# A change to a kernel

A Trainium2 kernel in raw Bass. Each change is traced through the code before it is run; then its result is given, and at the end why.

## The inputs

The reference program's inputs, by name, type and shape:

~~~text
x: float32 [1354, 256]
adj: float32 [1354, 1354]
L0_gnn_Wq: float32 [256, 256]
L0_gnn_bq: float32 [256]
L0_gnn_Wk: float32 [256, 256]
L0_gnn_bk: float32 [256]
L0_gnn_Wv: float32 [256, 256]
L0_gnn_bv: float32 [256]
L1_gnn_W_sa: float32 [256, 256]
L1_gnn_a_sa: float32 [1, 512]
L1_gnn_W_gcnb: float32 [256, 256]
L1_gnn_b_gcnb: float32 [256]
L1_gnn_Wa: float32 [1, 512]
L1_gnn_ba: float32 [1]
L1_gnn_Wb: float32 [1, 512]
L1_gnn_bb: float32 [1]
L2_gnn_W: float32 [256, 256]
L2_gnn_b: float32 [256]
L3_gnn_W: float32 [256, 256]
L3_gnn_U: float32 [256, 256]
~~~

## The kernel

This version passes the check below. Parts that the changes do not touch are left out, as marked.

~~~python
from contextlib import ExitStack
import concourse.bass as bass
from concourse import mybir
ALU = mybir.AluOpType
ACT = mybir.ActivationFunctionType
AX_X = mybir.AxisListType.X
F32 = mybir.dt.float32
F32R = mybir.dt.float32r
BF16 = mybir.dt.bfloat16
P = 128
N = 1354
D = 256
C = D // P
NB = -(-N // P)
LAST = N - (NB - 1) * P
W = D + 2
WA = D + 4
BANK = 512
PER = BANK // P
NG = -(-NB // PER)
TWICE = 52
# ... lines 22 to 28 stand in the diff
SLOTS = 15
SLOTS3 = 18
LAG3 = 15
RING = 3
# ... lines 33 to 37 left out
FAR = 1e30
TINY = 2.0 ** -60
# ... lines 40 to 47 stand in the diff
    return range(g * PER, min((g + 1) * PER, NB))
def last_of(g):
# ... lines 50 to 66 left out
        self.scores, self.shifts, self.moved, self.values, self.sums = scores, shifts, moved, values, sums
B0 = Banks([0, 1], [2, 3], [7, 3], [6, 5], [4, 5, 6, 7])
B3 = Banks([4, 5], [6, 7], [6, 7], [1, 2], [0, 1, 2, 3])
# ... lines 70 to 74 left out
XB_BANKS, XA_BANKS = [4, 5, 6, 7], [0, 1, 2, 3]
# ... lines 76 to 85 left out
def graph_layers_kernel(nc, x, adjT, wq, wk, wvT, wsa, wgcn, w2, w3, w3T, u3T, asa, cols, rws, eye, out):
    with ExitStack() as ctx:
        def sb(name, shape, dt=F32, home=ctx):
            return home.enter_context(nc.sbuf_tensor(name, shape, dt))
        def sem(name):
            return ctx.enter_context(nc.semaphore(name))
        def sems(name, n):
            return [sem(f"{name}{k}") for k in range(n)]
        def f(ap):
            return ap.bitcast(F32)
        x_sb = sb("x_sb", [P, NB, D])
        adjT_sb = sb("adjT_sb", [P, NB, N])
# ... lines 98 to 103 left out
        h_mid = sb("h_mid", [P, NB, C, P])
        with ExitStack() as early:
            p_hi, p_lo = sb("p_hi", [P, RING, BANK], F32R, early), sb("p_lo", [P, RING, BANK], F32R, early)
        more = sb("more", [P, 2 * RING, BANK])
        v_hi, v_lo = sb("v_hi", [P, NB, W], F32R), sb("v_lo", [P, NB, W], F32R)
# ... lines 109 to 113 left out
        s_sb = sb("s_sb", [P, SLOTS, BANK])
        with ExitStack() as early:
            m_masks = sb("m_masks", [P, 2, BANK], F32R, early)
        m_sb = sb("m_sb", [P, 2, BANK])
# ... lines 118 to 124 left out
        raw_a, raw_b = sb("raw_a", [P, C, WA]), sb("raw_b", [P, C, W])
# ... lines 126 to 128 left out
        w_lo = sb("w_lo", [P, RING, BANK], F32R)
        rows_sb = sb("rows_sb", [P, 3 * D + 2])
        cols_sb = sb("cols_sb", [P, 6, C])
        ident = sb("ident", [P, P])
        z_buf = sb("z_buf", [P, 4, D])
# ... lines 134 to 141 left out
        tail_lo = sb("tail_lo", [P, 1, W], F32R)
# ... lines 143 to 146 left out
        sx = sb("sx", [P, NB, 4])
        minus_r, e_left = sb("minus_r", [P, NB]), sb("e_left", [P, NB])
# ... lines 149 to 153 left out
        sal = sb("sal", [P, NB])
        deg = sb("deg", [P, NB])
# ... lines 156 to 162 stand in the diff
        def staged(k):
            return s_sb[:, k, :].rearrange("p (c n) -> p c n", c=C)
        totals = [t[:, :, :].rearrange("p c n -> p (c n)")[:, 0:BANK] for t in (raw_a, raw_b)]
        w_full = [t.rearrange("p b d -> p (b d)") for t in (z_buf[:, 0:2, :], z_buf[:, 2:4, :], asa_sb[:, :, :])]
        wq_sb = staged(11)
        wk_sb = s_sb[:, 12:14, :].rearrange("p k n -> p (k n)")[:, 0:C * (D + 1)].rearrange("p (c n) -> p c n", c=C)
        bq_rep = s_sb[:, 14, 0:C * P].rearrange("p (c n) -> p c n", c=C)
        left = s_sb[:, 0:3, :]
        t2 = s_sb[:, 3:7, :].rearrange("p (u h) (b d) -> p u (h b) d", u=2, d=D)
        w2_hi, w2_lo = [w_lo[:, k, :].rearrange("p (c n) -> p c n", c=C) for k in (2, 1)]
        bv_row, b2_row, g_row = rows_sb[:, 0:D], rows_sb[:, D:2 * D], rows_sb[:, 2 * D:]
        bq_col, bk_col = cols_sb[:, 0, :], cols_sb[:, 1, :]
        def slot(n):
# ... lines 176 to 204 stand in the diff
        def mask_tile(n):
            if n < 2:
                t = mid_hi[:, (n + 3) * BANK:(n + 4) * BANK]
# ... lines 208 to 211 left out
            elif n < 8:
                t = mid_hi[:, (n - 5) * BANK:(n - 4) * BANK]
            elif n < 10:
                t = s_masks[:, n - 1, :]
            elif n < 13:
                k = (0, 1280, 2304)[n - 10]
                t = mid_lo[:, k:k + BANK]
            elif n < 19 or n == NT - 1:
                t = (p_hi if n < 16 or n == NT - 1 else p_lo)[:, (n - 13) % RING if n < 19 else 0, :]
# ... lines 221 to 224 left out
            return t[0:rows(n % NB), 0:CW[n // NB]]
        def y_part(t, gi, m):
            return t[:, m, gi * BANK:gi * BANK + CW[gi]]
        def out2_part(b):
            return ps[0:rows(b), P2_BANKS[b], 0:D]
# ... lines 230 to 236 stand in the diff
        def turned(b, layer):
            return ps[:, TURNED[layer][b], 0:D].rearrange("p (c n) -> p c n", c=C)
# ... lines 239 to 242 left out
        cols_in, ident_in, w_in, wv_in, lw_in, row_in = (sem(n) for n in ("cols_in", "ident_in", "w_in", "wv_in", "lw_in",
                                                                          "row_in"))
        wsa_in, wg_in, w2_in, w3_in, asa_in = (sem(n) for n in ("wsa_in", "wg_in", "w2_in", "w3_in", "asa_in"))
        x_in, a_in = sems("x_in", NG), sems("a_in", 6)
        out_sent, pads_set, prep_v = sem("out_sent"), sem("pads_set"), sem("prep_v")
        gq_mm, col_mm, uw_mm, gram_mm = (sem(n) for n in ("gq_mm", "col_mm", "uw_mm", "gram_mm"))
        col_set, uw_set, gram_set, wlr_set, wext_set = (
            sem(n) for n in ("col_set", "uw_set", "gram_set", "wlr_set", "wext_set"))
        whi, wlo = sems("whi", 5), sems("wlo", 5)
        st, mv, veps, rstd, ln = (sem(n) for n in ("st", "mv", "veps", "rstd", "ln"))
        zd, zt, hhi, hlo, h_set = (sem(n) for n in ("zd", "zt", "hhi", "hlo", "h_set"))
        x_add = sems("x_add", 4)
        t_mm, t_hi, t_lo = sems("t_mm", 2), sems("t_hi", 2), sems("t_lo", 2)
        v_mm, vhi, vlo = sems("v_mm", 2), sems("vhi", 2), sem("vlo")
        s_mm, s_add, s_max, s_sub = sems("s_mm", 2), sems("s_add", 2), sems("s_max", 2), sems("s_sub", 2)
        mt_mm, mx_red, mx_sum, mx_set, mb_mm = (sems("mt_mm", 2), sems("mx_red", 2), sem("mx_sum"), sems("mx_set", 2),
                                                sems("mb_mm", 2))
        phi, pf, plo, agg = sem("phi"), sems("pf", 2), sem("plo"), sems("agg", 2)
        bv_add, rinv_set = sem("bv_add"), sems("rinv_set", 2)
        idle_set, r_set = sem("idle_set"), sem("r_set")
        nz_set, nz_sum, rdeg_set = sem("nz_set"), sem("nz_sum"), sem("rdeg_set")
        g_mm, ghi, glo, h_mm, h1hi, h1lo, sx_set = (
            sem(n) for n in ("g_mm", "ghi", "glo", "h_mm", "h1hi", "h1lo", "sx_set"))
        left_mm, left_set, row_hi, row_lo = (sem(n) for n in ("left_mm", "left_set", "row_hi", "row_lo"))
        right_set, el_set, el_eps = sem("right_set"), sem("el_set"), sem("el_eps")
        ahi, alo, alo_odd, xb_mm, xa_mm = sem("ahi"), sem("alo"), sem("alo_odd"), sem("xb_mm"), sem("xa_mm")
        masked, ramp_done, e_hi, e_f, e_lo = (sem(n) for n in ("masked", "ramp_done", "e_hi", "e_f", "e_lo"))
        zz_set, zz_max, t2_set, ez_set, ral_set, t2_scaled = (
            sem(n) for n in ("zz_set", "zz_max", "t2_set", "ez_set", "ral_set", "t2_scaled"))
        share_step, joined, th_set = (sem(n) for n in ("share_step", "joined", "th_set"))
# ... lines 273 to 279 stand in the diff
            if value > 0:
                eng.wait_ge(s, value)
# ... lines 282 to 286 left out
        def h_done(eng, layer, count):
            if layer in (0, 3):
                wait(eng, hlo, (NB if layer else 0) + count)
            else:
                wait(eng, h_set, count)
        def products(eng, out_ap, lhs, rhs, first, last):
            eng.matmul(out_ap, lhs[0], rhs[0], start=first, stop=False)
            eng.matmul(out_ap, lhs[0], rhs[1], start=False, stop=False)
            return eng.matmul(out_ap, lhs[1], rhs[0], start=False, stop=last)
        block = ctx.enter_context(nc.Block())
        @block.sync
        def _(sp):
# ... lines 299 to 303 left out
            def adj_part(gi, j0, j1, signal):
                at_ = slice(gi * BANK, gi * BANK + CW[gi])
# ... lines 306 to 320 left out
            sp.dma_start(rows_sb[:, :], rws.partition_broadcast(P)).then_inc(row_in, 16)
            weight(raw_a[:, :, 0:D], wsa, wsa_in)
            sp.dma_start(asa_sb[:, :, :], asa.partition_broadcast(P)).then_inc(asa_in, 16)
# ... lines 324 to 327 left out
            sp.wait_ge(wlo[1], 1)
            weight(raw_b[:, :, 0:D], wgcn, wg_in)
            sp.wait_ge(glo, NB)
            sp.dma_start(f(g[0][LAST:KEYS, NB - 1, :]), f(tail_lo[ONCE:LAST, 0, :])).then_inc(g_fill, 16)
# ... lines 332 to 348 stand in the diff
            sp.wait_ge(out_sent, 16 * NB)
        @block.gpsimd
        def _(pool):
            pool.memset(x_sb[64:P, NB - 1, :], 0.0).then_inc(pads_set, 1)
# ... lines 353 to 360 stand in the diff
                ins = pool.tensor_tensor(mr_all[:, b0:b1, 1], mr_all[:, b0:b1, 1], mhalf[:, 0:1].broadcast_to((P, b1 - b0)),
                                         ALU.pow)
                if layer == gi == 0:
                    ins.then_inc(ln, 1)
                    return
                ins.then_inc(rstd, 1)
                pool.wait_ge(rstd, NG * layer + gi)
                pool.tensor_tensor(mr_all[:, b0:b1, 0], mr_all[:, b0:b1, 0], mr_all[:, b0:b1, 1],
                                   ALU.mult).then_inc(ln, 1)
            def add_bv(b):
                pool.wait_ge(zd, b + 1)
                pool.tensor_tensor(x_sb[0:rows(b), b, :], x_sb[0:rows(b), b, :], bv_row[0:rows(b), :],
                                   ALU.add).then_inc(bv_add, 1)
# ... lines 374 to 414 left out
            for k in range(LEAD, NT + LEAD):
                if k + 1 < NT and (k + 1) % 2:
                    adj_lo(k + 1)
                if k == 26:
                    norm(2, 0)
                if k == 36:
                    norm(2, 1)
            def plus_eye(b):
                r, n = rows(b), (b // PER) * NB + b
# ... lines 424 to 438 stand in the diff
                pool.wait_ge(pf[1], n + 1)
                pool.wait_ge(phi, NT + n - 2)
                wait(pool, w_copied, n - 2)
                pool.tensor_tensor(full3(n), slot3(n), adj_tile(n), ALU.mult).then_inc(w_set, 1)
            def add_total(n):
                gi, j = n // NB, n % NB
                pool.wait_ge(pf[1], n + 1)
                r = totals[gi % 2][0:rows(j), 0:CW[gi]]
                if j == 1:
                    wait(pool, tot_mm, gi - 1)
                    pool.tensor_tensor(r, slot3(n - 1), slot3(n), ALU.add).then_inc(tot_add, 1)
                elif j > 1:
                    pool.wait_ge(tot_add, 10 * gi + j - 1)
                    pool.tensor_tensor(r, r, slot3(n)[0:rows(j), :], ALU.add).then_inc(tot_add, 1)
# ... lines 453 to 457 left out
        def _(act):
            def split(k, dst, src, scale=1.0):
                act.activation(dst, src, ACT.Copy, scale=scale).then_inc(whi[k], 1)
            def z(b, layer):
                act.wait_ge(ln, NG * layer + b // PER + 1)
                wait(act, zt, turns_before(layer) + b - 3)
                act.activation(z_buf[:, b % 4, :], x_sb[:, b, :], ACT.Identity, bias=mr_all[:, b, 0:1],
                               scale=mr_all[:, b, 1:2]).then_inc(zd, 1)
            def h_full(b):
# ... lines 467 to 473 stand in the diff
                act.activation(z_buf[:, b % 4, :], x_sb[:, b, :], ACT.Identity, bias=mr_all[:, b, 0:1],
                               scale=mr_all[:, b, 1:2]).then_inc(zd, 1)
            def h2_hi(b):
# ... lines 477 to 479 left out
                act.activation(g[0][0:r, b, 0:D], x_sb[0:r, b, :], ACT.Relu, bias=mr_all[0:r, b, 0:1],
# ... lines 481 to 487 stand in the diff
                    dst = tT[0][:, m, gi * BANK:gi * BANK + CW[gi]]
                    act.wait_ge(t_mm[a], 2 * gi + m + 1)
                    if a:
                        act.activation(dst, ps[:, bank, 0:CW[gi]], ACT.Copy, scale=TINY).then_inc(t_hi[a], 1)
                    else:
                        act.activation(dst, ps[:, bank, 0:CW[gi]], ACT.Identity, bias=bqk[:, m:m + 1]).then_inc(t_hi[a], 1)
            def values(b, a):
                bank = (B3 if a else B0).values[b % 2]
# ... lines 496 to 498 left out
                dst = (g[0] if a else v_hi)[0:rows(b), b, 0:D]
                if a == 0:
                    act.activation(r_all[0:rows(b), b:b + 1], ps[0:rows(b), bank, D:D + 1], ACT.Identity,
                                   bias=bqc[0:rows(b), 0:1]).then_inc(r_set, 1)
# ... lines 503 to 520 left out
            def g_hi(b):
                act.wait_ge(g_mm, b + 1)
                bank = item_bank("g", b)
                if b == NB - 1:
                    act.wait_ge(row_lo, 2)
                    act.activation(g[1][0:LAST, b, :], ps[0:LAST, bank, 0:W], ACT.Copy).then_inc(ghi, 1)
                act.activation(g[0][0:rows(b), b, :], ps[0:rows(b), bank, 0:W], ACT.Copy).then_inc(ghi, 1)
            def g_row_hi():
                act.wait_ge(row_in, 16)
                act.wait_ge(s_mm[0], NT)
                act.activation(g[0][96:P, NB - 1, :], g_row[96:P, :], ACT.Copy).then_inc(row_hi, 1)
# ... lines 532 to 538 stand in the diff
                act.wait_ge(left_mm, gi + 1)
                act.wait_ge(plo, 2 * SLOTS + gi + 1)
                bank = item_bank("left", gi)
                act.activation(left[:, gi, 0:CW[gi]], ps[:, bank, 0:CW[gi]], ACT.Copy).then_inc(left_set, 1)
                b0, b1 = blocks(gi)[0], last_of(gi)
                act.wait_ge(sx_set, b1)
                act.activation(e_left[:, b0:b1], sx[:, b0:b1, 1], ACT.Exp, scale=SLOPE).then_inc(el_set, 1)
# ... lines 546 to 548 left out
            act.activation(wk_sb[:, :, D:D + 1], bk_col.unsqueeze(2), ACT.Copy).then_inc(col_set, 1)
# ... lines 550 to 608 left out
            def adj_hi(n):
# ... lines 610 to 612 left out
                act.activation(at[0][:, n % RING, 0:CW[n // NB]], adj_rows(n, P), ACT.Copy).then_inc(ahi, 1)
                if n % NB == NB - 1:
                    act.activation(shifted(at[1], n), adj_rows(n, ONCE), ACT.Copy).then_inc(twice_set, 1)
            def exp1(n):
                act.wait_ge(ramp_done, n + 1)
# ... lines 618 to 629 stand in the diff
                    if gi == 2:
                        act.wait_ge(x_add[1], b % PER + 1)
                    act.activation(t2[0:rows(b), gi % 2, b % PER, :], ps[0:rows(b), XB_BANKS[b % PER], 0:D],
                                   ACT.Copy).then_inc(t2_set, 1)
# ... lines 634 to 637 left out
            def scale_b(gi):
                act.wait_ge(ral_set, 2 * gi + 2)
                for b in blocks(gi):
                    u, r = t2[0:rows(b), gi % 2, b % PER, :], rows(b)
                    act.wait_ge(t2_set, b + 1)
                    act.activation(u, u, ACT.Copy, scale=ral[0:r, b, 1:2]).then_inc(t2_scaled, 1)
# ... lines 644 to 746 left out
            def exp3(n):
                act.wait_ge(s_sub[1], n + 1)
                act.activation(slot3(n), slot3(n), ACT.Exp, scale=-1.0 / TINY).then_inc(pf[1], 1)
            def w_hi(n):
                w_done(act, n)
                wait(act, agg[1], n - 2)
                act.activation(ring(p_lo, n), full3(n), ACT.Copy).then_inc(phi, 1)
# ... lines 754 to 762 stand in the diff
            values(9, 1)
            exp3(1)
# ... lines 765 to 775 left out
        def _(dve):
            def split_lo(k, dst, src, hi, scale=None, count=1):
# ... lines 778 to 780 left out
                else:
                    dve.scalar_tensor_tensor(out=dst, in0=src, scalar=scale, in1=f(hi), op0=ALU.mult,
                                             op1=ALU.subtract).then_inc(wlo[k], 1)
# ... lines 784 to 788 left out
            def aggr(b, layer):
                dve.wait_ge(st, NB * layer + b + 1)
                dve.bn_aggr(mr_all[:, b, :], x_stats[:, b, :]).then_inc(mv, 1)
                if b + 1 == last_of(b // PER):
                    g0 = b // PER * PER
                    dve.wait_ge(mv, NB * layer + b + 1)
                    dve.tensor_scalar(mr_all[:, g0:b + 1, 0], mr_all[:, g0:b + 1, 0], -1.0, None, ALU.mult)
                    dve.tensor_scalar(mr_all[:, g0:b + 1, 1], mr_all[:, g0:b + 1, 1], EPS, None, ALU.add).then_inc(veps, 1)
# ... lines 797 to 803 stand in the diff
                    bank = (T3_BANKS[gi] if a else B0.moved)[m]
                    at_ = slice(gi * BANK, gi * BANK + CW[gi])
                    dve.wait_ge(t_hi[a], 2 * gi + m + 1)
                    if a:
                        dve.scalar_tensor_tensor(out=tT[1][:, m, at_], in0=ps[:, bank, 0:CW[gi]], scalar=TINY,
                                                 in1=f(tT[0][:, m, at_]), op0=ALU.mult, op1=ALU.subtract).then_inc(
                                                     t_lo[a], 1)
                    else:
                        dve.scalar_tensor_tensor(out=tT[1][:, m, at_], in0=ps[:, bank, 0:CW[gi]], scalar=bqk[:, m:m + 1],
                                                 in1=f(tT[0][:, m, at_]), op0=ALU.add, op1=ALU.subtract).then_inc(
# ... lines 814 to 818 left out
            def add(n):
# ... lines 820 to 827 left out
            def top(gi, a, op):
                k = len(blocks(gi))
                bank = (B3 if a else B0).shifts[gi % 2]
# ... lines 831 to 834 left out
                if a == 0:
# ... lines 836 to 838 left out
                    dve.tensor_tensor(mxr[:, gi % 2, 0:k], mxr[:, gi % 2, 0:k], r, ALU.add).then_inc(mx_sum, 1)
                    dve.wait_ge(mx_sum, gi + 1)
                    dve.tensor_tensor(mx[:, gi % 2, 0:k], mxr[:, gi % 2, 0:k], r, ALU.subtract).then_inc(mx_set[0], 1)
            def running(n, a, op):
                gi, j = n // NB, n % NB
# ... lines 844 to 852 stand in the diff
                    if j == 10:
                        dve.wait_ge(s_max[a], 10 * gi + 9)
                        wait(dve, mt_mm[a], gi - 1)
                        dve.tensor_tensor(m_sb[:, gi % 2, 0:CW[gi]], ps[:, B3.shifts[gi % 2], 0:CW[gi]], mine(n - 1),
                                          op).then_inc(s_max[a], 1)
                elif j == 1:
                    wait(dve, mt_mm[a], gi - 1)
                    dve.tensor_tensor(m, mine(n - 1), mine(n), op).then_inc(s_max[a], 1)
                else:
                    dve.wait_ge(s_max[a], 10 * gi + j - 1)
                    dve.tensor_tensor(m, m, mine(n), op).then_inc(s_max[a], 1)
            def shift(n, a):
                gi, j = n // NB, n % NB
# ... lines 866 to 872 stand in the diff
                dve.tensor_tensor(own(p_lo, n), slot(n), f(own(p_hi, n)), ALU.subtract).then_inc(plo, 1)
            def add_out(gi):
# ... lines 875 to 877 left out
                banks = slice(B0.sums[0], B0.sums[0] + b1 - b0)
                dve.reciprocal(rinv[:, b0:b1], ps[:, banks, D]).then_inc(rinv_set[0], 1)
                for b in blocks(gi):
                    r, bank = rows(b), B0.sums[b % PER]
                    dve.wait_ge(rinv_set[0], gi + 1)
                    dve.scalar_tensor_tensor(out=x_sb[0:r, b, :], in0=ps[0:r, bank, 0:D], scalar=rinv[0:r, b:b + 1],
                                             in1=x_sb[0:r, b, :], op0=ALU.mult, op1=ALU.add).then_inc(x_add[0], 1)
            def g_lo(b):
                r, bank = rows(b), item_bank("g", b)
                lo = g[1][0:r, b, :]
                if b == NB - 1:
                    dve.wait_ge(agg[0], NT)
                    lo = tail_lo[0:r, 0, :]
# ... lines 891 to 1029 left out
            def adj_lo(n):
                dve.wait_ge(ahi, n + 1)
                wait(dve, xb_mm, n - 2)
                if n < RING:
                    dve.wait_ge(h_mm, 2 * n + 2)
                dve.tensor_tensor(own(at[1], n), adj_rows(n, rows(n % NB)), f(own(at[0], n)), ALU.subtract).then_inc(alo, 1)
            def ramp(n):
                gi, j = n // NB, n % NB
                dve.wait_ge(masked, n + 1)
                if n == 0:
# ... lines 1040 to 1046 stand in the diff
                wait(dve, xa_mm, n - 2)
                dve.tensor_tensor(own(p_lo, n), sum1(n)[0:rows(n % NB), :], f(own(p_hi, n)), ALU.subtract).then_inc(e_lo, 1)
            def sums_b(gi):
                b0, b1 = blocks(gi)[0], last_of(gi)
                banks = slice(XB_BANKS[0], XB_BANKS[0] + b1 - b0)
                dve.wait_ge(xb_mm, NB * (gi + 1))
                dve.wait_ge(sx_set, b1)
                dve.tensor_tensor(zz[:, b0:b1, :], ps[:, banks, D:W], sx[:, b0:b1, 2:4], ALU.add).then_inc(zz_set, 1)
                dve.wait_ge(zz_set, gi + 1)
                dve.tensor_scalar(zz[:, b0:b1, :], zz[:, b0:b1, :], -87.0, None, ALU.max).then_inc(zz_max, 1)
            def gates(gi):
                b0, b1 = blocks(gi)[0], last_of(gi)
                dve.wait_ge(ez_set, gi + 1)
                dve.tensor_scalar(ez[:, b0:b1, :], ez[:, b0:b1, :], 1.0, None, ALU.add).then_inc(ral_set, 1)
                dve.wait_ge(ral_set, 2 * gi + 1)
                dve.reciprocal(ral[:, b0:b1, :], ez[:, b0:b1, :]).then_inc(ral_set, 1)
            def join(gi):
# ... lines 1064 to 1066 left out
                banks = slice(XA_BANKS[0], XA_BANKS[0] + b1 - b0)
# ... lines 1068 to 1251 left out
            def add3(n):
                gi, j = n // NB, n % NB
# ... lines 1254 to 1260 stand in the diff
                    wait(dve, tot_add, 10 * (k // NB) + max(k % NB, 1))
                if gi and j == 0:
# ... lines 1263 to 1269 stand in the diff
                dve.wait_ge(phi, NT + n - 2)
                dve.wait_ge(w_copied, n - 2)
                dve.tensor_tensor(full3(n), slot3(n), adj_tile(n), ALU.mult).then_inc(w_own, 1)
            def weights3_lo(n):
                dve.wait_ge(phi, NT + n + 1)
                dve.wait_ge(w_copied, n + 1)
                wait(dve, agg[1], n - 2)
                dve.tensor_tensor(own(w_lo, n), ps[0:rows(n % NB), COPY_BANK, 0:CW[n // NB]], f(own(p_lo, n)),
                                  ALU.subtract).then_inc(plo, 1)
            def values3_lo(b):
                r, bank = rows(b), B3.values[b % 2]
                dve.wait_ge(vhi[1], b + 1)
                dve.tensor_tensor(g[1][0:r, b, 0:D], ps[0:r, bank, 0:D], f(g[0][0:r, b, 0:D]), ALU.subtract).then_inc(vlo, 1)
# ... lines 1283 to 1352 left out
        def _(pe):
            def turn(b, layer):
                pe.wait_ge(zd, NB * layer + b + 1)
                if turned_before(b, layer):
# ... lines 1357 to 1366 stand in the diff
                    for c in range(C):
                        ins = pe.matmul(ps[:, bank, m * D:(m + 1) * D], lhsT[:, c, m * P:(m + 1) * P], rhs[:, c, :],
# ... lines 1369 to 1389 left out
            def project_full(out_ap, b, w, n, r):
                for c in range(C):
                    ins = pe.matmul(out_ap, h_mid[:, b, c, 0:r], w[:, c, 0:n], start=(c == 0), stop=(c == C - 1))
                return ins
# ... lines 1394 to 1403 left out
            def make_t(gi, a, parts=range(C)):
# ... lines 1405 to 1410 left out
                for m in parts:
# ... lines 1412 to 1415 left out
                    at_ = slice(gi * BANK, gi * BANK + CW[gi])
                    for c in range(C):
                        ins = products(pe, ps[:, bank, 0:CW[gi]],
                                       (wa_hi[:, c, m * P:(m + 1) * P], wa_lo[:, c, m * P:(m + 1) * P]),
                                       (hT[0][:, c, at_], hT[1][:, c, at_]), c == 0, c == C - 1)
                    ins.then_inc(t_mm[a], 1)
            def score(n, a):
                gi, j = n // NB, n % NB
                banks, layer = (B3, 3) if a else (B0, 0)
# ... lines 1425 to 1436 stand in the diff
            def turn_max(gi, a):
                bank = (B3 if a else B0).shifts[gi % 2]
                pe.wait_ge(s_max[a], 10 * (gi + 1))
                if gi == 2:
                    pe.wait_ge(s_sub[a], NB)
                for b in blocks(gi):
                    k = b % PER
                    ins = pe.transpose(ps[:, bank, k * P:(k + 1) * P], m_sb[:, gi % 2, k * P:(k + 1) * P], ident[:, :])
                ins.then_inc(mt_mm[a], 1)
            def spread_max(gi, a):
                bank = (B3 if a else B0).shifts[gi % 2]
# ... lines 1448 to 1453 left out
            def weighted(n, banks, left_, right_, cols_, before_lo, emptied):
                gi, j = n // NB, n % NB
                k = rows(j)
                for b in blocks(gi):
                    if j == 0 and b >= PER:
                        pe.wait_ge(emptied, b - PER + 1)
                    mine = slice((b % PER) * P, (b % PER) * P + rows(b))
                    out_ap = ps[0:rows(b), banks[b % PER], 0:cols_]
                    pe.matmul(out_ap, left_[0][0:k, n % RING, mine], right_[0][0:k, j, 0:cols_], start=(j == 0), stop=False)
                    pe.matmul(out_ap, left_[0][0:k, n % RING, mine], right_[1][0:k, j, 0:cols_], start=False, stop=False)
                before_lo()
                for b in blocks(gi):
                    mine = slice((b % PER) * P, (b % PER) * P + rows(b))
                    ins = pe.matmul(ps[0:rows(b), banks[b % PER], 0:cols_], left_[1][0:k, n % RING, mine],
                                    right_[0][0:k, j, 0:cols_], start=False, stop=(j == NB - 1))
                return ins
            def weighted_last(kind, n, banks, left_, right_, cols_, before_lo):
                gi = n // NB
                for u in range(2):
                    if u:
                        before_lo()
                        pe.wait_ge(twice_set, doubled(kind, n))
                    k = right_[u].shape[0]
                    for b in blocks(gi):
                        mine = slice((b % PER) * P, (b % PER) * P + rows(b))
                        ins = pe.matmul(ps[0:rows(b), banks[b % PER], 0:cols_], left_[u][0:k, n % RING, mine],
                                        right_[u][:, 0:cols_], start=False, stop=(u == 1))
                return ins
# ... lines 1482 to 1525 left out
            def item(kind, b):
# ... lines 1527 to 1536 left out
                else:
# ... lines 1538 to 1540 left out
                    elif kind_ == "h":
                        pe.wait_ge(h1lo, b_ + 1)
                        pe.wait_ge(sx_set, b_ + 1)
# ... lines 1544 to 1546 left out
            def project_g(b):
# ... lines 1548 to 1551 left out
                project_full(ps[0:rows(b), bank, 0:W], b, raw_b, W, rows(b)).then_inc(g_mm, 1)
            def project_h(b):
                h_done(pe, 1, b + 1)
# ... lines 1555 to 1561 stand in the diff
                for b in blocks(gi):
                    k = b % PER
                    ins = pe.transpose(ps[:, bank, k * P:(k + 1) * P], sx[:, b, 1:2].broadcast_to((P, P)), ident[:, :])
                ins.then_inc(left_mm, 1)
            for s in range(NB, NT + LAG):
                if s < NT:
                    score(s, 0)
                if s == 36:
                    pe.wait_ge(s_sub[0], 2 * NB)
# ... lines 1571 to 1599 left out
            def aggregate_b(n):
# ... lines 1601 to 1607 left out
                if n % NB == NB - 1:
                    pe.wait_ge(g_fill, 32)
                    weighted_last("b", n, XB_BANKS, at, (g[0][:, NB - 1, :], g[1][0:96 + ONCE, NB - 1, :]), W,
                                  lambda: pe.wait_ge(alo_odd if n % 2 else alo, n // 2 + 1)).then_inc(xb_mm, 1)
                else:
                    weighted(n, XB_BANKS, at, g, W, lambda: pe.wait_ge(alo_odd if n % 2 else alo, n // 2 + 1),
                             t2_set).then_inc(xb_mm, 1)
            def aggregate_a(n):
                gi = n // NB
                pe.wait_ge(e_hi, n + 1)
                pe.wait_ge(h1lo, n % NB + 1)
                if n == 0:
# ... lines 1620 to 1633 stand in the diff
                for b in range(NB):
                    ins = pe.matmul(ps[0:rows(b), COUNT_BANK, b:b + 1], counts[:, b * P:b * P + rows(b)], one_bf[:, 0:1],
# ... lines 1636 to 1671 left out
            def aggregate2(n):
# ... lines 1673 to 1684 left out
                for c in range(C):
                    out_ap = ps[:, Y_BANKS[gi][c], 0:CW[gi]]
                    mine = slice(c * P, (c + 1) * P)
# ... lines 1688 to 1690 left out
            def project2(b):
# ... lines 1692 to 1700 left out
                mine = slice(b * P, b * P + rows(b))
# ... lines 1702 to 1722 left out
                project2(b)
# ... lines 1724 to 1730 stand in the diff
                    pe.wait_ge(t_lo[1], 2 * NG)
                    h_done(pe, 3, NB)
# ... lines 1733 to 1759 stand in the diff
                if n < NT - 1:
                    ins.then_inc(agg[1], 1)
# ... lines 1762 to 1840 left out
~~~

## The check

Each version is built for the chip and then run in the instruction-level simulator with its race detector on. The run must end, and the outputs must be finite and agree with the reference within bounds. A version can fail by a data race, a semaphore race, a deadlock, NaN or inf, wrong values, a read of memory that it has not written, or a refusal by the build. The simulator fills memory that was never written with NaN and refuses most reads of bytes that still belong to an earlier tile.

## Change 1, to the kernel above

~~~diff
--- before.py
+++ after.py
@@ -22,7 +22,7 @@
 ONCE = LAST - TWICE
 KEYS = LAST + TWICE
 SHIFTED = slice(96, 96 + ONCE)
-DOUBLED = [("b", 10), ("a", 10), ("b", 21), ("a", 21), ("b", 32)] + [("3", n) for n in (10, 21, 32)]
+DOUBLED = [("b", 10), ("b", 21), ("b", 32)]
 NT = NG * NB
 CW = [min(BANK, N - g * BANK) for g in range(NG)]
 LAG = 15
@@ -40,8 +40,6 @@
 HALF_SCALE = 0.5 * D ** -0.5
 def rows(b):
     return LAST if b == NB - 1 else P
-def keys(b):
-    return KEYS if b == NB - 1 else P
 def doubled(kind, n):
     return DOUBLED.index((kind, n)) + 1
 def blocks(g):
@@ -156,7 +154,7 @@
         rdeg = sb("rdeg", [P, NB])
         rb = sb("rb", [P, NB])
         hT0 = [t[:, 0:C * N].rearrange("p (c n) -> p c n", c=C) for t in (big_hi, big_lo)]
-        hT3 = [t[:, :, :].rearrange("p b w -> p (b w)")[:, 0:C * (N + TWICE)].rearrange("p (c n) -> p c n", c=C) for t in (v_hi, v_lo)]
+        hT3 = [t[:, :, :].rearrange("p b w -> p (b w)")[:, 0:C * N].rearrange("p (c n) -> p c n", c=C) for t in (v_hi, v_lo)]
         g = [t[:, :].rearrange("p (b w) -> p b w", w=W) for t in (big_hi, big_lo)]
         tT = [t[:, 0:C * N].rearrange("p (c n) -> p c n", c=C) for t in (mid_hi, mid_lo)]
         at = [t[:, 0:RING * BANK].rearrange("p (r n) -> p r n", r=RING) for t in (mid_hi, mid_lo)]
@@ -176,29 +174,29 @@
             return s_sb[0:rows(n % NB), n % SLOTS, 0:CW[n // NB]]
         def slot3(n):
             k = n % SLOTS3
-            return (s_sb[:, k, :] if k < SLOTS else more[:, k - SLOTS, :])[0:keys(n % NB), 0:CW[n // NB]]
+            return (s_sb[:, k, :] if k < SLOTS else more[:, k - SLOTS, :])[0:rows(n % NB), 0:CW[n // NB]]
         def sum1(n):
             k = n % RAMPS
             t = s_sb[:, 7 + k, :] if k < 8 else (nz, nz_more)[k - 8][:, 0:2 * BANK].bitcast(F32)
-            return t[0:keys(n % NB), 0:CW[n // NB]]
+            return t[0:rows(n % NB), 0:CW[n // NB]]
         def far_mask(n):
             if n >= AHEAD:
                 return sum1(n)
             return far_bf[:, n * BANK:(n + 1) * BANK]
         def full3(n):
-            return w_full[n % RING][0:keys(n % NB), 0:CW[n // NB]]
+            return w_full[n % RING][0:rows(n % NB), 0:CW[n // NB]]
         def sum3(b):
             bank, col = SUMS3[b // PER][b % PER]
             return ps[0:rows(b), bank, col:col + D]
         def ring(t, n):
-            return t[0:keys(n % NB), n % RING, 0:CW[n // NB]]
+            return t[0:rows(n % NB), n % RING, 0:CW[n // NB]]
         def own(t, n):
             return t[0:rows(n % NB), n % RING, 0:CW[n // NB]]
         def shifted(t, n):
             return t[SHIFTED, n % RING, 0:CW[n // NB]]
         def adj_tile(n):
             gi, j = n // NB, n % NB
-            return adjT_sb[0:keys(j), j, gi * BANK:gi * BANK + CW[gi]]
+            return adjT_sb[0:rows(j), j, gi * BANK:gi * BANK + CW[gi]]
         def adj_rows(n, r):
             gi, j = n // NB, n % NB
             return adjT_sb[0:r, j, gi * BANK:gi * BANK + CW[gi]]
@@ -230,7 +228,7 @@
         def signs(k):
             return (nz, nz_more)[k % 2][0:rows(k), 0:N]
         def h_block(b, layer):
-            return [t[:, :, b * P:b * P + (keys if layer else rows)(b)] for t in (hT3 if layer == 3 else hT0)]
+            return [t[:, :, b * P:b * P + rows(b)] for t in (hT3 if layer == 3 else hT0)]
         ps = ctx.enter_context(nc.psum_tensor("ps", [P, 8, BANK], F32))
         def half_product(m):
             return ps[:, 7 - 4 * m, 0:C * (P + 2)].rearrange("p (k n) -> p k n", k=C)
@@ -273,7 +271,7 @@
         p2_mm, h2hi, h2lo, mask2, agg2 = (sem(n) for n in ("p2_mm", "h2hi", "h2lo", "mask2", "agg2"))
         rb_set, pre_add, y_hi, y_lo = (sem(n) for n in ("rb_set", "pre_add", "y_hi", "y_lo"))
         count_add, count_mm = sem("count_add"), sem("count_mm")
-        v_fill, g_fill, twice_set = sem("v_fill"), sem("g_fill"), sem("twice_set")
+        g_fill, twice_set = sem("g_fill"), sem("twice_set")
         eye_add, w_set, tot_add, tot_mm, last_sum = (sem(n) for n in ("eye_add", "w_set", "tot_add", "tot_mm", "last_sum"))
         w_own, w_copied = sem("w_own"), sem("w_copied")
         def wait(eng, s, value):
@@ -332,17 +330,8 @@
             sp.dma_start(f(g[1][SHIFTED, NB - 1, :]), f(tail_lo[0:ONCE, 0, :])).then_inc(g_fill, 16)
             sp.wait_ge(g_mm, NB)
             weight(raw_b[:, :, 0:D], w3, w3_in)
-            sp.wait_ge(g_fill, 32)
-            sp.wait_ge(h1lo, NB)
-            sp.dma_start(f(v_hi[LAST:KEYS, NB - 1, :]), f(v_lo[ONCE:LAST, NB - 1, :])).then_inc(v_fill, 16)
-            sp.dma_start(f(tail_lo[0:LAST, 0, :]), f(v_hi[0:LAST, NB - 1, :])).then_inc(v_fill, 16)
-            sp.dma_start(f(tail_lo[SHIFTED, 0, :]), f(v_lo[0:ONCE, NB - 1, :])).then_inc(v_fill, 16)
             sp.wait_ge(h_mm, NB)
             weight(raw_a[:, :, 0:D], w2, w2_in)
-            sp.wait_ge(vlo, 2 * NB)
-            sp.dma_start(f(g[0][LAST:KEYS, NB - 1, 0:D]), f(g[1][ONCE:LAST, NB - 1, 0:D])).then_inc(g_fill, 16)
-            sp.dma_start(f(tail_lo[0:LAST, 0, 0:D]), f(g[0][0:LAST, NB - 1, 0:D])).then_inc(g_fill, 16)
-            sp.dma_start(f(tail_lo[SHIFTED, 0, 0:D]), f(g[1][0:ONCE, NB - 1, 0:D])).then_inc(g_fill, 16)
             for b in range(NB):
                 sp.wait_ge(x_add[3], b + 1)
                 sp.dma_start(out[b * P:b * P + rows(b), :], x_sb[0:rows(b), b, :]).then_inc(out_sent, 16)
@@ -353,8 +342,6 @@
             pool.wait_ge(pads_set, 1)
             pool.memset(mhalf[:, :], -0.5).then_inc(pads_set, 1)
             pool.wait_ge(pads_set, 2)
-            pool.memset(f(tail_lo[64:P, 0, :]), 0.0).then_inc(pads_set, 1)
-            pool.wait_ge(pads_set, 3)
             def norm(layer, gi):
                 b0, b1 = blocks(gi)[0], last_of(gi)
                 pool.wait_ge(veps, NG * layer + gi + 1)
@@ -424,15 +411,6 @@
                 pool.wait_ge(mask2, n + 1)
                 pool.tensor_tensor(adjT_sb[0:r, b, b * P:b * P + r], adjT_sb[0:r, b, b * P:b * P + r], ident[0:r, 0:r],
                                    ALU.add).then_inc(eye_add, 1)
-                if b == NB - 1:
-                    pool.wait_ge(eye_add, NB)
-                    again = adjT_sb[64:KEYS, b, b * P + ONCE:N]
-                    pool.tensor_tensor(again, again, ident[64:KEYS, LAST:KEYS], ALU.add).then_inc(eye_add, 1)
-                    pool.wait_ge(eye_add, NB + 1)
-            norm(2, 2)
-            norm(3, 0)
-            for b in range(NB):
-                plus_eye(b)
             norm(3, 1)
             norm(3, 2)
             def weights3(n):
@@ -467,7 +445,7 @@
                 act.wait_ge(zt, turns_before(1) + b + 1)
                 if b == 0:
                     act.wait_ge(s_mm[0], NT)
-                act.activation(h_mid[:, b, :, 0:keys(b)], turned(b, 1)[:, :, 0:keys(b)], ACT.Relu).then_inc(h_set, 1)
+                act.activation(h_mid[:, b, :, 0:rows(b)], turned(b, 1)[:, :, 0:rows(b)], ACT.Relu).then_inc(h_set, 1)
             def z2(b):
                 act.wait_ge(ln, NG * 2 + b // PER + 1)
                 wait(act, h2lo, b - 3)
@@ -481,7 +459,7 @@
                                scale=mr_all[0:r, b, 1:2]).then_inc(h2hi, 1)
             def h_hi(b, layer):
                 act.wait_ge(zt, turns_before(layer) + b + 1)
-                act.activation(h_block(b, layer)[0], turned(b, layer)[:, :, 0:(keys if layer else rows)(b)], ACT.Relu).then_inc(hhi, 1)
+                act.activation(h_block(b, layer)[0], turned(b, layer)[:, :, 0:rows(b)], ACT.Relu).then_inc(hhi, 1)
             def t_hi_part(gi, a, parts=(0, 1)):
                 for m in parts:
                     bank = (T3_BANKS[gi] if a else B0.moved)[m]
@@ -532,7 +510,7 @@
             def h1_hi(b):
                 act.wait_ge(h_mm, b + 1)
                 bank = item_bank("h", b)
-                act.activation(sx[0:keys(b), b, :], ps[0:keys(b), bank, D:WA], ACT.Copy).then_inc(sx_set, 1)
+                act.activation(sx[0:rows(b), b, :], ps[0:rows(b), bank, D:WA], ACT.Copy).then_inc(sx_set, 1)
                 act.wait_ge(agg[0], 2 * NB + b + 1)
                 act.activation(v_hi[0:rows(b), b, 0:D], ps[0:rows(b), bank, 0:D], ACT.Copy).then_inc(h1hi, 1)
             def lay_left(gi):
@@ -618,12 +596,9 @@
                 wait(act, xa_mm, n - 2)
                 j = n % NB
                 act.wait_ge(right_set, j // PER + 1)
-                bias = minus_r[0:keys(j), j:j + 1]
+                bias = minus_r[0:rows(j), j:j + 1]
                 act.activation(ring(p_hi, n), sum1(n), ACT.Exp, bias=bias, scale=SLOPE - 1.0).then_inc(e_hi, 1)
                 act.activation(sum1(n), sum1(n), ACT.Exp, bias=bias, scale=SLOPE - 1.0).then_inc(e_f, 1)
-                if ("a", n) in DOUBLED:
-                    act.wait_ge(e_hi, n + 1)
-                    act.activation(shifted(p_lo, n), f(ring(p_hi, n))[0:ONCE, :], ACT.Copy).then_inc(twice_set, 1)
             def empty_b(gi):
                 act.wait_ge(zz_set, gi + 1)
                 for b in blocks(gi):
@@ -754,9 +729,6 @@
                 act.wait_ge(plo, NT + n)
                 act.activation(ps[0:rows(n % NB), COPY_BANK, 0:CW[n // NB]], full3(n)[0:rows(n % NB), :], ACT.Copy).then_inc(
                     w_copied, 1)
-                if ("3", n) in DOUBLED:
-                    act.wait_ge(phi, NT + n + 1)
-                    act.activation(shifted(w_lo, n), f(ring(p_lo, n))[0:ONCE, :], ACT.Copy).then_inc(twice_set, 1)
             t_hi_part(2, 1)
             values(8, 1)
             exp3(0)
@@ -797,7 +769,7 @@
             def h_lo(b, layer):
                 hi, lo = h_block(b, layer)
                 dve.wait_ge(hhi, (NB if layer else 0) + b + 1)
-                dve.scalar_tensor_tensor(out=lo, in0=turned(b, layer)[:, :, 0:(keys if layer else rows)(b)], scalar=0.0, in1=f(hi), op0=ALU.max,
+                dve.scalar_tensor_tensor(out=lo, in0=turned(b, layer)[:, :, 0:rows(b)], scalar=0.0, in1=f(hi), op0=ALU.max,
                                          op1=ALU.subtract).then_inc(hlo, 1)
             def t_lo_part(gi, a, parts=(0, 1)):
                 for m in parts:
@@ -844,9 +816,9 @@
                 if j == 0:
                     return
                 dve.wait_ge(s_add[a], n + 1)
-                m, mine = m_sb[0:(keys if a else rows)(j), gi % 2, 0:CW[gi]], slot3 if a else slot
+                m, mine = m_sb[0:rows(j), gi % 2, 0:CW[gi]], slot3 if a else slot
                 if a and gi:
-                    far = ps[0:keys(j), B3.shifts[gi % 2], 0:CW[gi]]
+                    far = ps[0:rows(j), B3.shifts[gi % 2], 0:CW[gi]]
                     wait(dve, s_max[a], 10 * gi + min(j, 9) - 1 if j > 1 else 0)
                     if j != 9:
                         dve.tensor_tensor(far, far, mine(n), op).then_inc(s_max[a], 1)
@@ -866,7 +838,7 @@
                 bank, mine = (B3 if a else B0).shifts[gi % 2], slot3 if a else slot
                 dve.wait_ge(mb_mm[a], gi + 1)
                 dve.wait_ge(s_max[a], 10 * (gi + 1))
-                dve.tensor_tensor(mine(n), mine(n), ps[0:(keys if a else rows)(j), bank, 0:CW[gi]], ALU.subtract).then_inc(s_sub[a], 1)
+                dve.tensor_tensor(mine(n), mine(n), ps[0:rows(j), bank, 0:CW[gi]], ALU.subtract).then_inc(s_sub[a], 1)
             def weights_lo(n):
                 dve.wait_ge(pf[0], n + 1)
                 wait(dve, agg[0], n - 2)
@@ -1040,7 +1012,7 @@
                     dve.wait_ge(plo, NT)
                 dve.wait_ge(left_set, gi + 1)
                 dve.wait_ge(sx_set, j + 1)
-                dve.scalar_tensor_tensor(out=sum1(n), in0=left[0:keys(j), gi, 0:CW[gi]], scalar=sx[0:keys(j), j, 0:1],
+                dve.scalar_tensor_tensor(out=sum1(n), in0=left[0:rows(j), gi, 0:CW[gi]], scalar=sx[0:rows(j), j, 0:1],
                                          in1=far_mask(n), op0=ALU.add, op1=ALU.max).then_inc(ramp_done, 1)
             def e_lo_part(n):
                 dve.wait_ge(e_f, n + 1)
@@ -1254,7 +1226,7 @@
                 dve.wait_ge(s_mm[1], n + 1)
                 for b in range(NB):
                     if (b // PER) * NB + b == n:
-                        dve.wait_ge(eye_add, b + 2 if b == NB - 1 else b + 1)
+                        dve.wait_ge(eye_add, b + 1)
                 if n >= SLOTS3:
                     k = n - SLOTS3
                     dve.wait_ge(w_set, k + 1)
@@ -1263,7 +1235,7 @@
                     dve.scalar_tensor_tensor(out=ps[:, B3.shifts[gi % 2], 0:CW[gi]], in0=adj_tile(n), scalar=0.0,
                                              in1=ps[:, B3.scores[n % 2], 0:CW[gi]], op0=ALU.is_le, op1=ALU.subtract)
                 dve.scalar_tensor_tensor(out=slot3(n), in0=adj_tile(n), scalar=0.0,
-                                         in1=ps[0:keys(j), B3.scores[n % 2], 0:CW[gi]], op0=ALU.is_le,
+                                         in1=ps[0:rows(j), B3.scores[n % 2], 0:CW[gi]], op0=ALU.is_le,
                                          op1=ALU.subtract).then_inc(s_add[1], 1)
             def times_s(n):
                 dve.wait_ge(pf[1], n + 1)
@@ -1357,10 +1329,6 @@
                     h_done(pe, layer, turned_before(b, layer))
                 for c in range(C):
                     ins = pe.transpose(turned(b, layer)[:, c, :], z_buf[:, b % 4, c * P:(c + 1) * P], ident[:, :])
-                if b == NB - 1 and layer:
-                    for c in range(C):
-                        ins = pe.matmul(turned(b, layer)[:, c, LAST:KEYS], z_buf[0:LAST, b % 4, c * P:(c + 1) * P],
-                                        ident[0:LAST, ONCE:LAST], start=True, stop=True)
                 ins.then_inc(zt, 1)
             def weight_product(bank, lhsT, rhs, halves=range(C)):
                 for m in halves:
@@ -1425,12 +1393,12 @@
                 h_done(pe, layer, j + 1)
                 hT = hT3 if a else hT0
                 wait(pe, s_add[a], n - 1)
-                at_, mine = slice(gi * BANK, gi * BANK + CW[gi]), slice(j * P, j * P + (keys if a else rows)(j))
+                at_, mine = slice(gi * BANK, gi * BANK + CW[gi]), slice(j * P, j * P + rows(j))
                 for c in range(C):
                     if a == 0 and n == 0 and c:
                         values(1, 0)
                     pe.wait_ge(t_lo[a], 2 * gi + c + 1)
-                    ins = products(pe, ps[0:(keys if a else rows)(j), banks.scores[n % 2], 0:CW[gi]],
+                    ins = products(pe, ps[0:rows(j), banks.scores[n % 2], 0:CW[gi]],
                                    (hT[0][:, c, mine], hT[1][:, c, mine]), (tT[0][:, c, at_], tT[1][:, c, at_]),
                                    c == 0, c == C - 1)
                 ins.then_inc(s_mm[a], 1)
@@ -1555,7 +1523,7 @@
                 pe.wait_ge(wext_set, 1)
                 pe.wait_ge(wsa_in, 16)
                 bank = item("h", b)
-                project_full(ps[0:keys(b), bank, 0:WA], b, raw_a, WA, keys(b)).then_inc(h_mm, 1)
+                project_full(ps[0:rows(b), bank, 0:WA], b, raw_a, WA, rows(b)).then_inc(h_mm, 1)
             def lay_left(gi):
                 bank = item("left", gi)
                 pe.wait_ge(sx_set, last_of(gi))
@@ -1620,14 +1588,8 @@
                     pe.wait_ge(left_set, NG)
                     pe.wait_ge(h1lo, NB)
                     h_done(pe, 1, NB)
-                if ("a", n) in DOUBLED:
-                    pe.wait_ge(v_fill, 48)
-                    pe.wait_ge(pads_set, 3)
-                    weighted_last("a", n, XA_BANKS, (p_hi, p_lo), (v_hi[0:KEYS, NB - 1, :], tail_lo[0:96 + ONCE, 0, :]), W,
-                                  lambda: pe.wait_ge(e_lo, n + 1)).then_inc(xa_mm, 1)
-                else:
-                    weighted(n, XA_BANKS, (p_hi, p_lo), (v_hi, v_lo), W, lambda: pe.wait_ge(e_lo, n + 1),
-                             joined).then_inc(xa_mm, 1)
+                weighted(n, XA_BANKS, (p_hi, p_lo), (v_hi, v_lo), W, lambda: pe.wait_ge(e_lo, n + 1),
+                         joined).then_inc(xa_mm, 1)
             def count_rows():
                 pe.wait_ge(count_add, 16 * NB)
                 pe.wait_ge(t2_set, 8)
@@ -1724,7 +1686,6 @@
             def aggregate3(n):
                 gi, j = n // NB, n % NB
                 k = rows(j)
-                twice = ("3", n) in DOUBLED
                 pe.wait_ge(phi, NT + n + 1)
                 if n == 0:
                     pe.wait_ge(vlo, 2 * NB)
@@ -1733,27 +1694,19 @@
                 if n == 2 * NB:
                     pe.wait_ge(s_add[1], NT)
                     pe.wait_ge(s_sub[1], 2 * NB)
-                if twice:
-                    pe.wait_ge(g_fill, 80)
                 for b in blocks(gi):
                     if gi < 2 and j == 0 and b % 2 == 0:
                         wait(pe, x_add[3], b - PER + 2)
                     mine = slice((b % PER) * P, (b % PER) * P + rows(b))
-                    if twice:
-                        pe.matmul(sum3(b), p_lo[0:KEYS, n % RING, mine], g[0][0:KEYS, j, 0:D], start=False, stop=False)
-                        continue
                     pe.matmul(sum3(b), p_lo[0:k, n % RING, mine], g[0][0:k, j, 0:D], start=(j == 0 and (gi == 2 or b % 2 == 0)),
                               stop=False)
                     pe.matmul(sum3(b), p_lo[0:k, n % RING, mine], g[1][0:k, j, 0:D], start=False, stop=False)
                 if n == NT - 1:
                     add_up(2)
                 pe.wait_ge(plo, NT + n + 1)
-                if twice:
-                    pe.wait_ge(twice_set, doubled("3", n))
                 for b in blocks(gi):
                     mine = slice((b % PER) * P, (b % PER) * P + rows(b))
-                    right = tail_lo[0:96 + ONCE, 0, 0:D] if twice else g[0][0:k, j, 0:D]
-                    ins = pe.matmul(sum3(b), w_lo[0:96 + ONCE if twice else k, n % RING, mine], right, start=False,
+                    ins = pe.matmul(sum3(b), w_lo[0:k, n % RING, mine], g[0][0:k, j, 0:D], start=False,
                                     stop=(j == NB - 1 and (gi == 2 or b % 2 == 1)))
                     if n == NT - 1:
                         ins.then_inc(last_sum, 1)
~~~

### Trace

1. The hunks in order.
- Constants: `DOUBLED` shrinks to the three "b" entries.
- `keys` is deleted.
- `hT3` takes row pitch N in place of N + TWICE.
- `slot3`, `sum1`, `full3`, `ring` and `adj_tile` use `rows`.
- `h_block` uses `rows`.
- Semaphore `v_fill` goes.
- The sync queue loses six DMAs (three on `v_fill`, three on `g_fill`) and three waits.
- Pool loses the `tail_lo` memset with its `pads_set` increment and wait.
- Pool loses the second eye add, and with it `norm(2, 2)`, `norm(3, 0)` and the loop that calls `plus_eye(b)`.
- ACT: `h_full`, `h_hi`, `h1_hi` and the exp bias are narrowed; the two `twice_set` copies go.
- DVE: `h_lo`, `running`, `shift`, the ramp and `add3` are narrowed; the `eye_add` wait becomes b + 1.
- PE: `turn`, `score`, `project_h`, `aggregate_a` and `aggregate3` lose the doubled forms.

2. Constants. LAST = 1354 - 1280 = 74, ONCE = 22, KEYS = 126, NB = 11, NG = 3, NT = 33. `doubled("b", n)` now gives 1, 2, 3 for n = 10, 21, 32. In the printed lines, `twice_set` is now raised only in `adj_hi`, at `if n % NB == NB - 1:`, thus three times. `weighted_last` is now called only with "b" and waits for 1, 2, 3. The counts agree.

3. `hT3`. Does the new pitch fit? C * N = 2708 words, and `v_hi` has 11 * 258 = 2838. The last block ends at 1280 + 74 = 1354 = N, so chunk 0 does not run into chunk 1. That closes.

4. Narrowed tiles. For j = 10, `score` writes PSUM partitions 0 to 73, `add3` reads `ps[0:rows(j), ...]`, and `slot3`, `running`, `shift`, `full3` and `ring` cover the same 74. In `aggregate3`, k = rows(j) = 74 bounds `p_lo`, `w_lo` and `g`. `weights3_lo` writes `own(w_lo, n)`, also 74 rows. Each reader named here stays inside what its writer fills. All starts are partition 0.

5. `aggregate_a` at n = 10. The plain `weighted` reads `p_hi`, `p_lo`, `v_hi[0:74, 10]` and `v_lo[0:74, 10]`. `e_lo_part` writes `own(p_lo, n)` and raises `e_lo`, on which `before_lo` waits. The `h1lo` waits remain in front. The code that fills `v_lo` is left out; the deleted DMAs copied its rows 0 to 73, which suits block 10 of `v_lo` holding those values. The `joined` wait applies only at j == 0, where `weighted` was already used. No fault is seen here.

6. Sync queue. Does the earlier load of w2 into `raw_a` overtake a reader? `project_h` reads `raw_a`, raises `h_mm`, and `sp.wait_ge(h_mm, NB)` still stands before `weight(raw_a[:, :, 0:D], w2, w2_in)`. The two remaining `g_fill` DMAs raise it to 32, which is what `pe.wait_ge(g_fill, 32)` wants. The waits for `v_fill` 48 and `g_fill` 80 went with their blocks.

7. `pads_set` now ends at 2 from the printed increments. The printed waits for 3 are gone. Whether a left-out line waits for 3 is not visible.

8. Pool, the hunk around `plus_eye`. After the change, the text runs from the body of `plus_eye`
`ALU.add).then_inc(eye_add, 1)`
straight to
`norm(3, 1)` and `norm(3, 2)`.
Is `plus_eye` still called? Its calls were `for b in range(NB):` / `plus_eye(b)`, and both lines carry a minus. The hunk header, 15 lines to 6, accounts for nine removed lines: five of the `if`, the two norms, the `for` and the call. So the function is defined and not called in any printed line. The left-out Pool lines before it (374 to 414) precede the definition. A call in 453 to 457 would have added the identity twice in the passing kernel and raised `eye_add` past the counts used there.

9. Who waits on `eye_add`? In `add3`, b = 0 gives (0 // 4) * 11 + 0 = 0, so at n = 0 DVE executes `dve.wait_ge(eye_add, b + 1)`, a wait for 1. No printed instruction raises `eye_add` any longer. That wait cannot be met, and DVE would stop at the first layer-3 score tile at the latest.

10. Does something stop earlier? `norm(2, 2)` is also gone. Each norm raises `ln` once. Layers 0 and 1 give 6; `norm(2, 0)` at k = 26 and `norm(2, 1)` at k = 36 give 8. ACT in `h2_hi(b)` has `act.wait_ge(ln, NG * 2 + b // PER + 1)`; for b = 8 this is 6 + 2 + 1 = 9. The next Pool norm in order is `norm(3, 1)`, the only printed possibility for the ninth increment.

11. Can `norm(3, 1)` run? It begins with `pool.wait_ge(veps, NG * layer + gi + 1)` = 9 + 1 + 1 = 11. `veps` rises once per group in `aggr`, so 11 means layer-3 statistics of group 1 exist. `aggr(b, 3)` waits for `st` >= 33 + b + 1. The lines that raise `st` and those that form x for layer 3 are left out, but layer 3's input follows layer 2, whose rows for blocks 8 to 10 need `ln` at 9.

12. Should Pool get past `veps`, does it then go on? Counting `rstd`: layer 0, gi 0 returns without raising it, so after `norm(2, 1)` it stands at 7. `norm(3, 1)` raises it to 8, then waits `pool.wait_ge(rstd, NG * layer + gi)` = 10. No later Pool instruction can raise it, since Pool executes its queue in order and stands at that wait. So Pool hangs there even if `veps` reached 11. So `ln` stays at 8 and ACT never passes a wait for 9.

13. Could another fault be met before this? Up to the wait for `ln` 9 the run covers layers 0 and 1, whose changed parts include steps 2, 5, 6 and the narrowed `sum1`, `sx` and `h_mid`. `ramp` reads `left[0:74]` and `sx[0:74]`; `h1_hi` writes `sx[0:74]` for block 10, which matches. In `turn`, the deleted matmuls wrote columns 74 to 125 of the turned tile. The transpose of the whole z block still fills the tile, and its readers take only 74 columns. `ins` is still the last transpose, so `zt` still follows all of them: the Trainium skill states that matmuls complete in program order. No race or unwritten read shows in these parts.

14. Is it a refusal by the build? The dropped calls leave legal code; an uncalled function emits nothing, and the printed references to `keys` and `v_fill` are removed. Nothing printed would be refused.

15. Weighing. The cleanup of the doubled tail also took away `norm(2, 2)`, `norm(3, 0)` and all `plus_eye` calls. ACT waiting for `ln` 9, Pool for `veps` 11 or `rstd` 10, and DVE for `eye_add` 1 are each certain on every schedule, and the first two come before any layer-3 value. The missing identity would also spoil values, but the run should never get that far. The forecast is a deadlock, met first in layer 2.

Verdict before the run: it deadlocks (chance of passing: 2 in 100).

### Result

The version deadlocked.

~~~text
DeadlockException: Deadlock detected!
simulate(): machine quiescent with 19 timeline(s) still parked — deadlock:
  Core 0: DVE waits for PL, PL waits for DVE.
  Core 0: DVE is stuck at I-2856 (TensorScalarPtr, kernel.py:1073): ln (Sem146) is 8 and must be >= 9. PL I-262 (TensorTensor, kernel.
~~~

## Trying a fix

Steps 8 and 10 to 12 found this: the message's `ln` at 8, wanted at 9, is the increment of the deleted `norm(2, 2)`, though the printed waiter is DVE. Pool's entry is cut. The repair restores both norms and the `plus_eye` loop at their old place.

~~~diff
--- before.py
+++ after.py
@@ -412,4 +412,8 @@
                 pool.tensor_tensor(adjT_sb[0:r, b, b * P:b * P + r], adjT_sb[0:r, b, b * P:b * P + r], ident[0:r, 0:r],
                                    ALU.add).then_inc(eye_add, 1)
+            norm(2, 2)
+            norm(3, 0)
+            for b in range(NB):
+                plus_eye(b)
             norm(3, 1)
             norm(3, 2)
~~~

With `norm(2, 2)` and `norm(3, 0)` back, `ln` reaches 9 and 10, and `rstd` has the counts that `norm(3, 1)` wants. The loop raises `eye_add` to NB = 11, which meets the narrowed wait for b + 1 in `add3`. The second eye add stays out, as no reader takes rows past 74. The remaining risk is a fault in layer 3 that the deadlock hid, in a left-out line using the doubled tail. That weighs little. Chance of passing: 88 in 100.

The patched version passed the check.

The run confirms that the four restored lines suffice in the simulator, with no fault hidden behind the deadlock; no chip ran them. The patch cures the fault and gives up no part of the narrowing. "No reader takes rows past 74" is too wide: `adj_hi` reads `adj_rows(n, P)`, all 128 rows of block 10, but earlier, in layer 1. No other printed place needs mending.

## Why change 1 failed

A wait needs an increment that some engine issues; the rule comes from the code and the message. Before the change, Pool's plain calls after `plus_eye` supplied the ninth increment of `ln`, the `rstd` counts before `norm(3, 1)` and the `eye_add` increments in queue order, layer 2 before layer 3. The Trainium skill's page on debugging hangs lists unsatisfiable semaphore waits as a cause, so a chip would hang too (not run).

The trace in hindsight. The trace's verdict was right, by the right cause. Step 8 decided it by reading the minus signs on the calls, and step 10 by its count of `ln`.

Step 15 is false in saying the waits, with "DVE for `eye_add` 1" among them, "are each certain on every schedule": DVE parks at its `ln` wait, which stands in left-out lines, and layer-3 `add3` is not reached.

The other recounted numbers hold: `veps` 11, `rstd` 8 against 10, nine removed lines, 2708 of 2838 words. The patched version has neither the `rstd` nor the `eye_add` fault. Its pass also settles the doubts of steps 5 and 7, which rested on left-out lines, for the simulator only. Step 11 leaned on left-out lines for `st`; the cycle of DVE and Pool fits it. Step 13 missed that the printed `lay_left` transposes and the `e_left` exponential read all 128 rows of block 10 of `sx`, of which `h1_hi` now writes 74; the pass makes it likely that left-out lines write the rest.

To carry over. When a block is removed from the end of a nested function, check whether the deleted lines at outer indentation are calls, and recount every semaphore that those calls raised against the waits that remain.
